# A change to a kernel

A Trainium2 kernel in raw Bass. Each change is traced through the code before it is run; then its result is given, and at the end why.

## The inputs

The reference program's inputs, by name, type and shape:

~~~text
x: float32 [8, 112, 512]
ctx_2048: float32 [8, 375, 512]
mask_Bx1xSxS2_ff0: float32 [8, 1, 112, 375]
L0_xattn_ln1_scale: float32 [512]
L0_xattn_ln1_offset: float32 [512]
L0_xattn_wq1: float32 [512, 2048]
L0_xattn_bq1: float32 [2048]
L0_xattn_wk1: float32 [512, 2048]
L0_xattn_bk1: float32 [2048]
L0_xattn_wv1: float32 [512, 2048]
L0_xattn_bv1: float32 [2048]
L0_xattn_wo1: float32 [2048, 512]
L0_xattn_bo1: float32 [512]
L0_xattn_bias_k1: float32 [1, 1, 16, 128]
L0_xattn_bias_v1: float32 [1, 1, 16, 128]
L0_xattn_ln2_scale: float32 [512]
L0_xattn_ln2_offset: float32 [512]
L0_xattn_wq2: float32 [512, 2048]
L0_xattn_bq2: float32 [2048]
L0_xattn_wk2: float32 [512, 2048]
L0_xattn_bk2: float32 [2048]
L0_xattn_wv2: float32 [512, 2048]
L0_xattn_bv2: float32 [2048]
L0_xattn_wo2: float32 [2048, 512]
L0_xattn_bo2: float32 [512]
L0_xattn_bias_k2: float32 [1, 1, 16, 128]
L0_xattn_bias_v2: float32 [1, 1, 16, 128]
L0_xattn_ln_mlp_scale: float32 [512]
L0_xattn_ln_mlp_offset: float32 [512]
L0_xattn_w_fc1: float32 [512, 2048]
L0_xattn_b_fc1: float32 [2048]
L0_xattn_w_fc2: float32 [2048, 512]
L0_xattn_b_fc2: float32 [512]
L1_xattn_Wq: float32 [512, 512]
L1_xattn_bq: float32 [512]
L1_xattn_Wk: float32 [512, 128]
L1_xattn_bk: float32 [128]
L1_xattn_Wv: float32 [512, 128]
L1_xattn_bv: float32 [128]
L1_xattn_Wo: float32 [512, 512]
L1_xattn_bo: float32 [512]
L1_xattn_gamma: float32 [512]
L1_xattn_beta: float32 [512]
~~~

## The kernel

This version passes the check below. Parts that the changes do not touch are left out, as marked.

~~~python
from contextlib import ExitStack
import numpy as np
import concourse.bass as bass
from concourse import mybir
from concourse.alu_op_type import AluOpType as ALU
F32 = mybir.dt.float32
F32R = mybir.dt.float32r
ACT = mybir.ActivationFunctionType
AX = mybir.AxisListType
P = 128
B, S, D = 8, 112, 512
T = 375
T1 = T + 1
C = D // P
LAYERS = 2
H, HD = 16, 128
G = 4
HG = H // G
TILES = [(0, 128), (128, 128), (256, T1 - 256)]
NT = len(TILES)
# ... lines 21 to 23 left out
KV, HS = 8, 16
# ... lines 25 to 29 left out
SETS = LAYERS * G
BODIES = SETS * B
MLP_BLOCK = SETS * 4
LAST_BLOCK = MLP_BLOCK + 2 * MG
SCALE0 = float(HD) ** -0.5
SCALE1 = float(HS) ** -0.5
# ... lines 36 to 42 stand in the diff
P_FC1 = P_NORM + 3 * 2 * C
P_BK1 = P_FC1 + F // P
P_ALL = P_BK1 + 1
def build(nc, x_d, ctx_d, mask_d, w_d, wkv_d, par_d, pick_d, rows_d, wrow_d, gb_d, out_d, stop_after=None):
    st = ExitStack()
    with st:
# ... lines 49 to 56 left out
        x_sb = sb("x_sb", [S, B, D])
        hT = sb("hT", [P, C, B, S])
        w_split = sb("w_split", [P, 4, 2, 4 * D], F32R)
        w_raw = sb("w_raw", [P, 2, 4 * D])
        ctx_raw = sb("ctx_raw", [P, 2, C, T])
# ... lines 62 to 73 left out
        kbias_s = sb("kbias_s", [P, 2, H], F32R)
        v_all = sb("v_all", [P, 2 * NT * D])
        v_sb = v_all[:, :].rearrange("p (s i n) -> p s i n", s=2, i=NT)
        q_sb = sb("q_sb", [S, D])
# ... lines 78 to 84 stand in the diff
        wrow = sb("wrow", [P, 3, D])
        bo_bc = sb("bo_bc", [S, D])
        stats = sb("stats", [S, B, 6])
        mv = sb("mv", [S, B, 2])
# ... lines 89 to 93 left out
        wkv_raw = w_raw[:, 0, 0:2 * C * P].rearrange("p (k c n) -> p k c n", k=2, c=C)
# ... lines 95 to 101 left out
        VW = NT * KV * 2 * HS
        v_wide = v_all[:, 0:2 * VW].rearrange("p (s i k n) -> p s i k n", s=2, i=NT, k=KV)
        PT = NT * J * S
        raw = w_raw[:, :, :].rearrange("p s n -> p (s n)")
# ... lines 106 to 108 left out
        pT1 = [[free[k].rearrange("p (i n) -> p i n", i=NT) for k in order]
# ... lines 110 to 120 left out
        x_loaded, par_loaded, out_stored, consts = sem("x_loaded"), sem("par_loaded"), sem("out_stored"), sem("consts")
        waited = sem("waited")
        ctx_loaded = [sem("ctx_loaded0"), sem("ctx_loaded1")]
        w_loaded = [sem("w_loaded0"), sem("w_loaded1")]
        mask_loaded = [sem("mask_loaded0"), sem("mask_loaded1")]
        bo_loaded, wrow_loaded, gb_loaded, wkv_loaded = sem("bo_loaded"), sem("wrow_loaded"), sem("gb_loaded"), sem("wkv_loaded")
        pick_loaded = sem("pick_loaded")
        by_sp = {n: sem(n) for n in ("rows_loaded0", "rows_loaded1")}
        rows_loaded = list(by_sp.values())
        by_pe = {n: sem(n) for n in ("q_mm", "qt_mm", "k_mm", "s_mm", "t_mm", "pv_mm", "v_mm", "y_mm", "ht_mm",
                                     "fc1_mm", "fc2_mm", "vc_mm", "kc_mm", "s1_mm", "t1_mm", "pv1_mm",
                                     "pick_mm", "z_mm")}
# ... lines 133 to 145 stand in the diff
            for s in sems.values():
                eng.sem_inc(s, CREDIT)
        def settle(eng):
            eng.sem_inc(waited, 1)
        def w_of(kind, lo):
            return w_split[:, kind, lo, :].rearrange("p (c n) -> p c n", c=4)
        WV, WQ, WK, WO = range(4)
        W1, W2 = 0, 1
        LQ, LO = 0, 1
        block = st.enter_context(nc.Block())
        @block.sync
        def _(sp):
            def context(n, b, slot):
# ... lines 159 to 169 stand in the diff
                with sp.Fori(0, G) as g:
                    w = lay * G + g
                    sp.wait_ge(q_out, w * B + CREDIT)
                    sp.wait_ge(v_out, w * B * NT + CREDIT)
                    sp.wait_ge(v_row, w * B + CREDIT)
                    sp.dma_start(wrow[:, :, :], wrow_d[w].partition_broadcast(P)).then_inc(wrow_loaded, 16)
                    for j in range(2, 6):
                        sp.wait_ge(w_lo, 16 * w + 4 * (j - 1) + CREDIT)
                        sp.dma_start(w_raw[:, j % 2, :], w_d[4 * w + j]).then_inc(w_loaded[j % 2], 16)
                    with sp.Fori(0, B // 2 - 1) as bp:
                        for bb in range(2):
                            context(w * B + 2 * bp + bb + 2, 2 * bp + bb + 2, bb)
                    for bb in range(2):
                        context(w * B + B + bb, bb, bb)
            if stop_after == "L0":
                sp.wait_ge(y_add, BODIES + CREDIT)
                sp.dma_start(out_d.rearrange("b s d -> s b d"), x_sb[:, :, :]).then_inc(out_stored, 16)
                sp.wait_ge(out_stored, 16)
                for s in range(2):
                    sp.wait_ge(ctx_loaded[s], 16 * (BODIES // 2 + 1))
                    sp.wait_ge(w_loaded[s], 16 * (MLP_BLOCK // 2 + 1))
                return
            sp.wait_ge(bo_add, LAYERS * B + CREDIT)
            sp.dma_start(bo_bc[:, :], rows_d[LAYERS, :].partition_broadcast(S)).then_inc(bo_loaded, 16)
            with sp.Fori(0, MG) as m:
                for j in range(2):
                    sp.wait_ge(w_lo, 4 * (MLP_BLOCK + 2 * m + j + 1) + CREDIT)
                    sp.dma_start(w_raw[:, j, :], w_d[MLP_BLOCK + 2 * m + j + 2]).then_inc(w_loaded[j], 16)
            sp.wait_ge(bo_add, (LAYERS + 1) * B + CREDIT)
            sp.dma_start(bo_bc[:, :], rows_d[LAYERS + 1, :].partition_broadcast(S)).then_inc(bo_loaded, 16)
            sp.dma_start(wrow[:, :, :], wrow_d[SETS].partition_broadcast(P)).then_inc(wrow_loaded, 16)
            for s in range(2):
                sp.dma_start(mask_sb[:, s, :], mask_d[s]).then_inc(mask_loaded[s], 16)
            sp.wait_ge(w_lo, 4 * (LAST_BLOCK + 1) + CREDIT)
            sp.dma_start(wkv_raw, wkv_d).then_inc(wkv_loaded, 16)
            sp.wait_ge(hm_lo, 2 * C + CREDIT)
            sp.dma_start(pick_raw, pick_d).then_inc(pick_loaded, 16)
            def keys_of(i):
                sp.wait_ge(k1_lo, i + 1 + CREDIT)
                for k in range(KV):
                    kv = ORDER[k]
                    sp.wait_ge(kh_out, KV * i + k - 1 + CREDIT)
                    for part in range(4):
                        first = kv % 2 * 4 * HS + part * HS
                        sp.dma_start(k_rows[k % 2][first:first + HS, :], f32(kh_s[kv * HS:(kv + 1) * HS, part % 2, 1:T1])
                                     ).then_inc(rows_loaded[k % 2], 16)
            sp.wait_ge(w_lo, 4 * (LAST_BLOCK + 2) + CREDIT)
# ... lines 217 to 229 left out
            for b in range(B):
                sp.wait_ge(fin, b + 1 + CREDIT)
                sp.dma_start(out_d[b], x_sb[:, b, :]).then_inc(out_stored, 16)
            sp.wait_ge(out_stored, 16 * B)
        @block.gpsimd
        def _(pool):
# ... lines 236 to 240 left out
            for s in range(2):
                pool.memset(f32(ctx_s[:, s, :, :, 0:1]), 0.0).then_inc(consts, 1)
                pool.memset(p_sb[:, s, T1:NT * P], 0.0).then_inc(consts, 1)
            def add_bias_rows(times):
                pool.wait_ge(bo_loaded, (times + 1) * 16)
                for b in range(B):
                    pool.wait_ge(hn_out, times * B + b + 1 + CREDIT)
                    pool.tensor_tensor(x_sb[:, b, :], x_sb[:, b, :], bo_bc[:, :], ALU.add).then_inc(bo_add, 1)
            def body(n, bb, g):
                pool.wait_ge(v_out, NT * n + 1 + CREDIT)
                settle(pool)
                pool.tensor_copy(v_sb[0:1, bb, 0, :], wrow[0:1, 2, :]).then_inc(v_row, 1)
                for h in range(HG):
                    pool.wait_ge(s_mm, HG * n + h - 1 + CREDIT)
                    settle(pool)
                    pool.tensor_copy(kT_s[:, h % 2, :, 0:1], f32(kbias_s[:, :, bass.ds(g * HG + h, 1)])).then_inc(k_col, 1)
            with pool.Fori(0, LAYERS) as lay:
                add_bias_rows(lay)
                pool.wait_ge(kbias, 2 * lay + 2 + CREDIT)
                settle(pool)
                with pool.Fori(0, G) as g:
                    w = lay * G + g
                    pool.wait_ge(wrow_loaded, (w + 1) * 16)
# ... lines 264 to 271 left out
            pool.wait_ge(g_lo, MG * FT * 2 + CREDIT)
            pool.memset(f32(own[:, 0:at[1]]), 0.0).then_inc(wide_zero, 1)
            pool.memset(v_all[:, 0:2 * VW], 0.0).then_inc(wide_zero, 1)
            for s in range(2 * J):
                pool.memset(p_sb[:, s, T:NT * P], 0.0).then_inc(wide_zero, 1)
            def take_x(b):
                pool.wait_ge(ht_mm, (LAYERS + 1) * B + b + CREDIT)
                settle(pool)
                pool.tensor_copy(xb_sb.unsqueeze(1), x_sb[:, bass.ds(b, 1), :]).then_inc(x_taken, 1)
                pool.tensor_tensor(x_sb[:, bass.ds(b, 1), :], x_sb[:, bass.ds(b, 1), :], bo_bc[:, :].unsqueeze(1),
                                   ALU.add).then_inc(bo_add, 1)
            pool.wait_ge(bo_loaded, (LAYERS + 2) * 16)
            pool.wait_ge(m_add, MG * B + CREDIT)
            take_x(0)
            def context_lo(i, slot):
                pool.wait_ge(ctx_hi, BODIES + i + 1 + CREDIT)
                settle(pool)
                pool.tensor_tensor(ctx_s[:, slot, 1, :, 1:T1], ctx_raw[:, slot], f32(ctx_s[:, slot, 0, :, 1:T1]),
                                   ALU.subtract).then_inc(ctx_lo, 1)
            def keys_out(i, ks, ctxs):
                for k in ks:
                    kv = ORDER[k]
                    rows = slice(kv % 2 * 4 * HS, (kv % 2 + 1) * 4 * HS)
                    if kv % 2:
                        pool.wait_ge(kh_out, KV * i + k + CREDIT)
                        pool.wait_ge(ctx_lo, BODIES + ctxs + CREDIT)
# ... lines 298 to 300 left out
                    settle(pool)
# ... lines 302 to 307 left out
            with pool.Fori(0, B // 2 - 1) as t:
# ... lines 309 to 311 left out
                    keys_out(i + 1, range(0, 4), i + 2)
                    context_lo(i + 2, bb)
                    keys_out(i + 1, range(4, KV), i + 3)
            keys_out(B - 1, range(KV), B)
# ... lines 316 to 322 stand in the diff
                    cols = slice(c * D, (c + 1) * D)
                    act.activation(w_split[:, kind, 0, cols], w_raw[:, slot, cols], ACT.Copy).then_inc(w_hi, 1)
            def split_context(n, slot, loads):
                act.wait_ge(ctx_loaded[slot], 16 * loads)
                act.wait_ge(k_mm, HG * (n - 1) + CREDIT)
                act.activation(ctx_s[:, slot, 0, :, 1:T1], ctx_raw[:, slot], ACT.Copy).then_inc(ctx_hi, 1)
            def split_h(n, b):
                act.wait_ge(q_mm, n + CREDIT)
                settle(act)
                act.activation(hb_s[:, 0], hT[:, :, b, :], ACT.Copy).then_inc(hb_hi, 1)
            def key_hi(n, h, lay, g):
                act.wait_ge(k_mm, HG * n + h + 1 + CREDIT)
                act.wait_ge(s_mm, HG * n + h - 1 + CREDIT)
                settle(act)
                act.activation(kT_s[:, h % 2, 0, 1:T1], k_ps[h % 2][:, 1:T1], ACT.Identity,
                               bias=par[:, bass.ds(lay * P_LAYER + P_BK + g * HG + h, 1)]).then_inc(k_hi, 1)
            def exps(n, h):
                act.wait_ge(max_done, HG * n + h + 1 + CREDIT)
# ... lines 341 to 343 left out
            def probs_out(n, h):
                act.wait_ge(t_mm, HG * n + h + 1 + CREDIT)
                act.wait_ge(pv_mm, HG * n + h - 1 + CREDIT)
                act.activation(pT_sb[:, h % 2, :], t_ps[:, 0:NT * S], ACT.Copy).then_inc(pt_out, 1)
            def heads_hi(n):
                act.wait_ge(pv_mm, HG * (n + 1) + CREDIT)
                act.wait_ge(y_mm, n + CREDIT)
                act.activation(oT_s[:, 0], o_ps[:, 0:HG * S].rearrange("p (h q) -> p h q", h=HG),
                               ACT.Copy).then_inc(o_hi, 1)
            def queries_hi(n, bk, scale):
# ... lines 354 to 383 stand in the diff
                    act.wait_ge(ht_mm, times * B + 2 * i + 1 + CREDIT)
                    settle(act)
                    for c in range(C):
                        cols = a_ps[:, c * S:(c + 1) * S]
                        if par_at is None:
                            act.activation(hT[:, c, 2 * i, :], cols, ACT.Copy).then_inc(ht_even, 1)
                        else:
# ... lines 391 to 417 stand in the diff
            input_out(LAYERS, P_NORM + LAYERS * 2 * C)
            act.wait_ge(ht_even, B * C // 2 * (LAYERS + 1) + CREDIT)
            act.wait_ge(ht_odd, B * C // 2 * (LAYERS + 1) + CREDIT)
            act.wait_ge(y_mm, BODIES + CREDIT)
            for c in range(C):
                for half in range(2):
# ... lines 424 to 429 stand in the diff
                        k = half * FT + f
                        cols = slice(half * HB * S, (half + 1) * HB * S)
                        act.wait_ge(fc1_mm, 2 * FT * m + k + 1 + CREDIT)
                        act.wait_ge(g_lo, 2 * FT * m + k - 1 + CREDIT)
                        settle(act)
                        act.activation(gelu[:, k % 2, :], bank[k % 4][:, 0:HB * S], ACT.Gelu,
                                       bias=par[:, bass.ds(P_FC1 + m * FT + f, 1)]).then_inc(gelu_done, 1)
                        act.wait_ge(gelu_done, 2 * FT * m + k + 1 + CREDIT)
                        act.activation(g_s[:, 0, f, cols], gelu[:, k % 2, :], ACT.Copy).then_inc(g_hi, 1)
                split_block(W1, 0, MLP_BLOCK // 2 + m + 2)
                act.wait_ge(fc2_mm, B * (m + 1) + CREDIT)
                split_block(W2, 1, MLP_BLOCK // 2 + m + 2)
# ... lines 442 to 447 left out
            def split_context1(i, slot, loads):
                act.wait_ge(ctx_loaded[slot], 16 * loads)
                act.wait_ge(kc_mm, i - 1 + CREDIT)
                act.activation(ctx_s[:, slot, 0, :, 1:T1], ctx_raw[:, slot], ACT.Copy).then_inc(ctx_hi, 1)
            def input_hi(i):
                act.wait_ge(ht_mm, (LAYERS + 1) * B + i + 1 + CREDIT)
                act.wait_ge(q_mm, BODIES + i + CREDIT)
                act.activation(hb_s[:, 0], b_ps[:, 0:C * S].rearrange("p (c q) -> p c q", c=C), ACT.Copy).then_inc(hb_hi, 1)
            def keys1_hi(i):
                act.wait_ge(kc_mm, i + 1 + CREDIT)
                act.wait_ge(kh_out, KV * i + CREDIT)
                act.activation(kh_s[:, 0, 1:T1], c_ps[:, 1:T1], ACT.Identity, bias=par[:, P_BK1:P_BK1 + 1]).then_inc(k1_hi, 1)
# ... lines 460 to 470 left out
            def probs1_out(i, slot, k, t):
                if t == 0:
                    act.wait_ge(pv1_mm, 2 * i + SLOT_FREE[k] + CREDIT)
                act.wait_ge(t1_mm, NT * (KV * i + k) + t + 1 + CREDIT)
                act.activation(pT1[slot][k][:, t, :], t1_ps[t][:, 0:J * S], ACT.Copy).then_inc(pt1_out, 1)
            def sums_wide(i, slot, last):
                act.wait_ge(z1_inv, i + 1 + CREDIT)
                act.wait_ge(qt_mm, BODIES + i + (1 if last else 2) + CREDIT)
                act.activation(rz_wide, zsum1[:, slot].unsqueeze(3).broadcast_to([S, J, KV, HS]), ACT.Copy).then_inc(z_wide, 1)
            def sums_out(i):
                act.wait_ge(z_mm, i + 1 + CREDIT)
                act.wait_ge(o_lo, BODIES + i + CREDIT)
                act.activation(on_sb[:, :], b_ps[:, 0:J * S], ACT.Copy).then_inc(z_out, 1)
            def heads1_hi(i):
                act.wait_ge(o_norm, i + 1 + CREDIT)
                act.wait_ge(y_mm, BODIES + i + CREDIT)
# ... lines 487 to 535 left out
        def _(pe):
# ... lines 537 to 545 left out
            def values(n, i, slot, w, part=None):
                first, rows = TILES[i]
                if i == 0:
                    pe.wait_ge(ctx_lo, n + 1 + CREDIT)
                    pe.wait_ge(w_lo, 16 * w + 4 + CREDIT)
                out = (a_ps, b_ps, a_ps)[i]
                if i == 2 and (part is None or 0 in part):
                    pe.wait_ge(v_out, NT * n + 1 + CREDIT)
                mm = product(out[0:rows, :], [
                    (lambda l, c=c: ctx_s[:, slot, l, c, first:first + rows], lambda l, c=c: w_of(WV, l)[:, c, :])
                    for c in range(C)], part)
                if part is None or C - 1 in part:
                    mm.then_inc(v_mm, 1)
            def queries(n, kind):
                pe.wait_ge(hb_lo, n + 1 + CREDIT)
                product(a_ps[0:S, :], [(lambda l, c=c: hb_s[:, l, c, :], lambda l, c=c: w_of(kind, l)[:, c, :])
                                       for c in range(C)]).then_inc(q_mm, 1)
            def queries_turn(n, out):
                pe.wait_ge(q_out, n + 1 + CREDIT)
# ... lines 565 to 567 left out
            def keys(n, h, slot):
                pe.wait_ge(k_lo, HG * n + h - 1 + CREDIT)
# ... lines 570 to 572 left out
            def scores(n, h):
                pe.wait_ge(qt_lo, n + 1 + CREDIT)
                pe.wait_ge(k_lo, HG * n + h + 1 + CREDIT)
# ... lines 576 to 578 left out
            def probs_turn(n, h):
                pe.wait_ge(p_norm, HG * n + h + 1 + CREDIT)
                pe.wait_ge(pt_out, HG * n + h + CREDIT)
                for t in range(NT):
                    mm = pe.transpose(t_ps[:, t * S:(t + 1) * S], p_sb[:, h % 2, t * P:(t + 1) * P], ident[0:S, 0:S])
                mm.then_inc(t_mm, 1)
            def head_out(n, h, slot):
                pe.wait_ge(pt_out, HG * n + h + 1 + CREDIT)
                if h == 0:
                    pe.wait_ge(v_out, NT * (n + 1) + CREDIT)
                    pe.wait_ge(v_row, n + 1 + CREDIT)
                    pe.wait_ge(o_lo, n + CREDIT)
                for t, (_, rows) in enumerate(TILES):
                    mm = pe.matmul(o_ps[:, h * S:(h + 1) * S], v_sb[0:rows, slot, t, h * P:(h + 1) * P],
                                   pT_sb[0:rows, h % 2, t * S:(t + 1) * S], start=(t == 0), stop=(t == NT - 1))
                mm.then_inc(pv_mm, 1)
            def project(n, kind, bk=b_ps):
# ... lines 596 to 602 stand in the diff
                queries(n, WQ)
                pe.wait_ge(w_lo, 16 * w + 12 + CREDIT)
                keys(n, 0, bb)
                pe.wait_ge(y_add, n + CREDIT)
                queries_turn(n, b_ps)
                keys(n, 1, bb)
                scores(n, 0)
                keys(n, 2, bb)
                scores(n, 1)
                probs_turn(n, 0)
                keys(n, 3, bb)
# ... lines 614 to 635 stand in the diff
                for b in range(B):
                    pe.wait_ge(hn_out, times * B + b + 1 + CREDIT)
                    if b % 2:
                        pe.wait_ge(ht_odd, C * (times * B // 2 + b // 2) + CREDIT)
                    else:
                        pe.wait_ge(ht_even, C * (times * B // 2 + b // 2) + CREDIT)
                    for c in range(C):
# ... lines 643 to 663 stand in the diff
            with pe.Fori(0, MG) as m:
                pe.wait_ge(w_lo, 4 * (MLP_BLOCK + 2 * m + 1) + CREDIT)
                for half in range(2):
                    for f in range(FT):
                        k = half * FT + f
                        cols = slice(half * HB * S, (half + 1) * HB * S)
                        if k < FT * 2:
                            pe.wait_ge(hm_lo, 2 * C + CREDIT)
# ... lines 672 to 675 left out
                pe.wait_ge(w_lo, 4 * (MLP_BLOCK + 2 * m + 2) + CREDIT)
                for b in range(B):
                    pe.wait_ge(g_lo, 2 * FT * m + (FT if b < HB else 2 * FT) + CREDIT)
                    pe.wait_ge(m_add, B * m + b - 1 + CREDIT)
                    product(bank[4 + b % 2][0:S, :], [
                        (lambda l, f=f: g_s[:, l, f, b * S:(b + 1) * S], lambda l, f=f: w_of(W2, l)[:, f, :])
                        for f in range(FT)]).then_inc(fc2_mm, 1)
            pe.wait_ge(ht_even, B * C // 2 * (LAYERS + 1) + CREDIT)
            pe.wait_ge(ht_odd, B * C // 2 * (LAYERS + 1) + CREDIT)
# ... lines 685 to 690 left out
            def keys1(i, slot):
                pe.wait_ge(y_add, BODIES + i - 1 + CREDIT)
                pe.wait_ge(ctx_lo, BODIES + i + 1 + CREDIT)
                product(c_ps[:, 0:T1], [(lambda l, c=c: wk1_s[:, l, c, :], lambda l, c=c: ctx_s[:, slot, l, c, :])
                                        for c in range(C)]).then_inc(kc_mm, 1)
            def queries1(i):
                pe.wait_ge(hb_lo, BODIES + i + 1 + CREDIT)
                product(b_ps[0:S, :], [(lambda l, c=c: hb_s[:, l, c, :], lambda l, c=c: w_of(LQ, l)[:, c, :])
                                       for c in range(C)]).then_inc(q_mm, 1)
            def values1(i, slot, loads):
                pe.wait_ge(k1_lo, i + 1 + CREDIT)
                pe.wait_ge(ctx_loaded[slot], 16 * loads)
# ... lines 703 to 708 left out
            def pick_pair(i, c):
                if c == 0:
                    pe.wait_ge(qt_lo, BODIES + i + 1 + CREDIT)
# ... lines 712 to 715 left out
                for l in range(2):
                    first = c * P + 2 * HS * (1 - l)
# ... lines 718 to 813 left out
            pe.wait_ge(w_lo, 4 * (LAST_BLOCK + 2) + 1 + CREDIT)
# ... lines 815 to 817 left out
            values1(0, 0, BODIES // 2 + 1)
            queries_turn(BODIES, b_ps)
# ... lines 820 to 828 left out
            with pe.Fori(0, B // 2 - 1) as t:
                for bb in range(2):
                    body1(2 * t + bb, bb, BODIES // 2 + t + 1 + bb, False)
            for bb in range(2):
                body1(B - 2 + bb, bb, BODIES // 2 + B // 2, bb == 1)
# ... lines 834 to 840 stand in the diff
            def split_block(kind, slot, blocks, chunks=range(4)):
                for c in chunks:
                    cols = slice(c * D, (c + 1) * D)
                    low(w_split[:, kind, 0, cols], w_split[:, kind, 1, cols], w_raw[:, slot, cols], w_hi, 4 * blocks + c + 1, w_lo)
            def split_context(n, slot):
                low(ctx_s[:, slot, 0, :, 1:T1], ctx_s[:, slot, 1, :, 1:T1], ctx_raw[:, slot], ctx_hi, n + 1, ctx_lo)
            def split_h(n, b):
                low(hb_s[:, 0], hb_s[:, 1], hT[:, :, b, :], hb_hi, n + 1, hb_lo)
            def add_out(n, b, bk=b_ps):
                dve.wait_ge(y_mm, n + 1 + CREDIT)
                dve.tensor_tensor(x_sb[:, b, :], x_sb[:, b, :], bk[0:S, :], ALU.add).then_inc(y_add, 1)
            def queries_out(n, bk=a_ps):
                dve.wait_ge(q_mm, n + 1 + CREDIT)
                dve.tensor_tensor(q_sb[:, :], bk[0:S, :], wrow[0:S, 0, :], ALU.add).then_inc(q_out, 1)
            def queries_lo(n, bk, scale):
                dve.wait_ge(qt_hi, n + 1 + CREDIT)
                dve.scalar_tensor_tensor(qT_s[:, 1], bk[:, 0:HG * S].rearrange("p (h q) -> p h q", h=HG), scale,
                                         f32(qT_s[:, 0]), ALU.mult, ALU.subtract).then_inc(qt_lo, 1)
            def value_out(n, i, slot):
                dve.wait_ge(v_mm, NT * n + i + 1 + CREDIT)
                if i == 0:
                    dve.wait_ge(pv_mm, HG * (n - 1) + CREDIT)
                rows = TILES[i][1]
                dve.tensor_tensor(v_sb[0:rows, slot, i, :], (a_ps, b_ps, a_ps)[i][0:rows, :], wrow[0:rows, 1, :],
                                  ALU.add).then_inc(v_out, 1)
            def key_lo(n, h, lay, g):
                dve.wait_ge(k_hi, HG * n + h + 1 + CREDIT)
                dve.scalar_tensor_tensor(kT_s[:, h % 2, 1, 1:T1], k_ps[h % 2][:, 1:T1],
                                         par[:, bass.ds(lay * P_LAYER + P_BK + g * HG + h, 1)],
                                         f32(kT_s[:, h % 2, 0, 1:T1]), ALU.add, ALU.subtract).then_inc(k_lo, 1)
            def row_max(n, h):
                dve.wait_ge(s_mm, HG * n + h + 1 + CREDIT)
                dve.tensor_reduce(nmax[:, 0, h:h + 1], s_ps[h % 2][0:S, 0:T1], AX.X, ALU.max, negate=True).then_inc(max_done, 1)
            def normalise(n, h):
                dve.wait_ge(exp_done, HG * n + h + 1 + CREDIT)
                dve.reciprocal(rz[:, 0, h:h + 1], zsum[:, 0, h:h + 1]).then_inc(z_inv, 1)
                dve.wait_ge(z_inv, HG * n + h + 1 + CREDIT)
                dve.tensor_scalar(p_sb[:, h % 2, 0:T1], p_sb[:, h % 2, 0:T1], rz[:, 0, h:h + 1], None,
                                  ALU.mult).then_inc(p_norm, 1)
            def heads_lo(n):
# ... lines 881 to 936 stand in the diff
                dve.wait_ge(ht_mm, times * B + b - 1 + CREDIT)
                dve.tensor_scalar(hn[:, b % 2, :], x_sb[:, b, :], mv[:, b, 0:1], rstd[:, 2, b:b + 1],
                                  ALU.subtract, ALU.mult).then_inc(hn_out, 1)
            def input_odd(times, b, par_at):
                dve.wait_ge(ht_mm, times * B + b + 1 + CREDIT)
                for c in range(C):
                    cols = b_ps[:, c * S:(c + 1) * S]
                    if par_at is None:
                        dve.tensor_copy(hT[:, c, b, :], cols).then_inc(ht_odd, 1)
# ... lines 946 to 986 stand in the diff
            input_norm(LAYERS, P_NORM + LAYERS * 2 * C)
            for c in range(C):
                for half in range(2):
# ... lines 990 to 995 stand in the diff
                    for f in range(FT):
                        k = half * FT + f
                        cols = slice(half * HB * S, (half + 1) * HB * S)
                        low(g_s[:, 0, f, cols], g_s[:, 1, f, cols], gelu[:, k % 2, :], g_hi, 2 * FT * m + k + 1, g_lo)
                for b in range(B):
                    if b == 2:
                        split_block(W1, 0, MLP_BLOCK + 2 * m + 2)
                    dve.wait_ge(fc2_mm, B * m + b + 1 + CREDIT)
                    dve.tensor_tensor(x_sb[:, b, :], x_sb[:, b, :], bank[4 + b % 2][0:S, :], ALU.add).then_inc(m_add, 1)
                split_block(W2, 1, MLP_BLOCK + 2 * m + 3)
            low(wk1_s[:, 0].rearrange("p c n -> p (c n)"), wk1_s[:, 1].rearrange("p c n -> p (c n)"),
                wkv_raw[:, 0].rearrange("p c n -> p (c n)"), w_hi, 4 * (LAST_BLOCK + 2) + 1, w_lo)
            def values1_out(i, slot):
                dve.wait_ge(vc_mm, i + 1 + CREDIT)
                dve.wait_ge(pv1_mm, 2 * i - 2 + CREDIT)
                for t in range(NT):
                    rows = P if t < NT - 1 else T - (NT - 1) * P
# ... lines 1013 to 1024 left out
            def masked(i, slot, k, js=range(J)):
                dve.wait_ge(t1_mm, NT * (KV * i + k - 1) + CREDIT)
# ... lines 1027 to 1035 left out
            def probs1_odd(i, slot, k):
                dve.wait_ge(pv1_mm, 2 * i + SLOT_FREE[k] + CREDIT)
                dve.wait_ge(t1_mm, NT * (KV * i + k) + 2 + CREDIT)
# ... lines 1039 to 1046 left out
            def heads1_lo(i):
                low(oT_s[:, 0], oT_s[:, 1], on_sb[:, :].rearrange("p (j q) -> p j q", j=J), o_hi, BODIES + i + 1, o_lo)
# ... lines 1049 to 1059 left out
            def body1(i, slot, loads, last):
                if last:
                    for k in range(2, KV):
                        if k == 7:
                            sums_inverse(i, slot)
                        step(i, slot, k, following=k + 2 < KV)
                    heads1_norm(i)
# ... lines 1067 to 1072 stand in the diff
                step(i, slot, 4, soon=lambda: queries_lo(BODIES + i + 1, b_ps, SCALE1))
                step(i, slot, 5, soon=lambda: values1_out(i + 1, 1 - slot))
                dve.wait_ge(mask_loaded[1 - slot], 16 * B // 2 if loads is None else 16 * (loads - 1 + slot))
                step(i, slot, 6)
                sums_inverse(i, slot)
                step(i, slot, 7)
# ... lines 1079 to 1084 stand in the diff
            queries_out(BODIES, b_ps)
            dve.wait_ge(wide_zero, 2 + CREDIT)
            values1_out(0, 0)
            queries_lo(BODIES, b_ps, SCALE1)
# ... lines 1089 to 1092 left out
            step(0, 0, 1)
            with dve.Fori(0, B // 2 - 1) as t:
                for bb in range(2):
                    body1(2 * t + bb, bb, t + 2, False)
# ... lines 1097 to 1103 stand in the diff
                                  ALU.subtract, ALU.mult).then_inc(m_add, 1)
                dve.wait_ge(m_add, B * MG + 2 * b + 1 + CREDIT)
                dve.tensor_tensor(x_sb[:, b, :], x_sb[:, b, :], gb[:, 0, :], ALU.mult).then_inc(m_add, 1)
                dve.wait_ge(m_add, B * MG + 2 * b + 2 + CREDIT)
                dve.tensor_tensor(x_sb[:, b, :], x_sb[:, b, :], gb[:, 1, :], ALU.add).then_inc(fin, 1)
def lay_out(a):
# ... lines 1110 to 1114 left out
    for i in range(LAYERS):
        for g in range(G):
# ... lines 1117 to 1125 left out
    par = []
# ... lines 1127 to 1140 left out
    last = np.zeros((3, D), np.float32)
    last[0] = by_j(f["L1_xattn_bq"])
# ... lines 1143 to 1160 left out
~~~

## The check

Each version is built for the chip and then run in the instruction-level simulator with its race detector on. The run must end, and the outputs must be finite and agree with the reference within bounds. A version can fail by a data race, a semaphore race, a deadlock, NaN or inf, wrong values, a read of memory that it has not written, or a refusal by the build. The simulator fills memory that was never written with NaN and refuses most reads of bytes that still belong to an earlier tile.

## Change 1, to the kernel above

~~~diff
--- before.py
+++ after.py
@@ -36,7 +36,7 @@
 EPS0, EPS1 = 1e-5, 1e-6
 CREDIT = 8
 FIRST = 0
-LN_STEPS = 2 * B + 6
+LN_STEPS = B + 6
 PASSES = ((0, 0), (0, 1), (1, 0))
 P_BK, P_BIASK, P_LAYER = 0, H, 2 * H
 P_NORM = LAYERS * P_LAYER
@@ -78,7 +78,7 @@
         p_sb = sb("p_sb", [S, 2 * J, NT * P])
         kh_s = sb("kh_s", [P, 2, T1], F32R)
         pT_sb = f32(kh_s[:, :, :].rearrange("p l t -> p (l t)"))[:, 0:2 * NT * S].rearrange("p (s n) -> p s n", s=2)
-        hn = v_sb[0:S, 0, 0:2, :]
+        hn = v_sb[0:S, 1, 0:2, :]
         gelu = v_sb[:, 0, 0:2, 0:HB * S]
         ident = sb("ident", [P, P])
         par = sb("par", [P, P_ALL])
@@ -133,13 +133,13 @@
         by_act = {n: sem(n) for n in ("w_hi", "ctx_hi", "hb_hi", "qt_hi", "k_hi", "exp_done", "pt_out", "o_hi", "root",
                                       "ht_even", "hm_hi", "gelu_done", "g_hi", "k1_hi", "exp1", "pt1_out", "qh_out", "z_out", "z_wide", "pick_out")}
         by_dve = {n: sem(n) for n in ("w_lo", "ctx_lo", "hb_lo", "q_out", "qt_lo", "k_lo", "max_done", "z_inv", "p_norm",
-                                      "v_out", "o_lo", "y_add", "ln_step", "hn_out", "ht_odd", "kbias", "hm_lo", "g_lo",
+                                      "v_out", "o_lo", "y_add", "ln_step", "row_step", "hn_out", "ht_odd", "kbias", "hm_lo", "g_lo",
                                       "vc_out", "k1_lo", "rmax1", "nmax1", "z1_inv", "pt1_odd", "o_norm", "m_add", "fin")}
         by_pool = {n: sem(n) for n in ("k_col", "v_row", "bo_add", "pool_step", "wide_zero", "x_taken", "kh_out")}
         q_mm, qt_mm, k_mm, s_mm, t_mm, pv_mm, v_mm, y_mm, ht_mm, fc1_mm, fc2_mm, vc_mm, kc_mm, s1_mm, t1_mm, pv1_mm, pick_mm, z_mm = by_pe.values()
         (w_hi, ctx_hi, hb_hi, qt_hi, k_hi, exp_done, pt_out, o_hi, root, ht_even, hm_hi, gelu_done, g_hi, k1_hi, exp1,
          pt1_out, qh_out, z_out, z_wide, pick_out) = by_act.values()
-        (w_lo, ctx_lo, hb_lo, q_out, qt_lo, k_lo, max_done, z_inv, p_norm, v_out, o_lo, y_add, ln_step, hn_out, ht_odd,
+        (w_lo, ctx_lo, hb_lo, q_out, qt_lo, k_lo, max_done, z_inv, p_norm, v_out, o_lo, y_add, ln_step, row_step, hn_out, ht_odd,
          kbias, hm_lo, g_lo, vc_out, k1_lo, rmax1, nmax1, z1_inv, pt1_odd, o_norm, m_add, fin) = by_dve.values()
         k_col, v_row, bo_add, pool_step, wide_zero, x_taken, kh_out = by_pool.values()
         def credit(eng, sems):
@@ -159,11 +159,12 @@
                 sp.wait_ge(ctx_lo, n - 1 + CREDIT)
                 sp.dma_start(ctx_raw[:, slot], ctx_d[b]).then_inc(ctx_loaded[slot], 16)
             credit(sp, by_sp)
+            sp.dma_start(ctx_raw[:, 0], ctx_d[0]).then_inc(ctx_loaded[0], 16)
+            sp.dma_start(w_raw[:, 0, :], w_d[0]).then_inc(w_loaded[0], 16)
+            sp.dma_start(par[:, :], par_d).then_inc(par_loaded, 16)
             sp.dma_start(x_sb[:, :, :], x_d.rearrange("b s d -> s b d")).then_inc(x_loaded, 16)
-            sp.dma_start(par[:, :], par_d).then_inc(par_loaded, 16)
-            for s in range(2):
-                sp.dma_start(ctx_raw[:, s], ctx_d[s]).then_inc(ctx_loaded[s], 16)
-                sp.dma_start(w_raw[:, s, :], w_d[s]).then_inc(w_loaded[s], 16)
+            sp.dma_start(w_raw[:, 1, :], w_d[1]).then_inc(w_loaded[1], 16)
+            sp.dma_start(ctx_raw[:, 1], ctx_d[1]).then_inc(ctx_loaded[1], 16)
             with sp.Fori(0, LAYERS) as lay:
                 sp.wait_ge(bo_add, lay * B + CREDIT)
                 sp.dma_start(bo_bc[:, :], rows_d[lay, :].partition_broadcast(S)).then_inc(bo_loaded, 16)
@@ -316,7 +317,6 @@
         @block.scalar
         def _(act):
             credit(act, by_act)
-            act.wait_ge(par_loaded, 16)
             def split_block(kind, slot, loads, chunks=range(4)):
                 act.wait_ge(w_loaded[slot], loads * 16)
                 for c in chunks:
@@ -354,30 +354,31 @@
                 act.wait_ge(qt_mm, n + 1 + CREDIT)
                 act.activation(qT_s[:, 0], bk[:, 0:HG * S].rearrange("p (h q) -> p h q", h=HG), ACT.Copy,
                                scale=scale).then_inc(qt_hi, 1)
-            def body(n, bb, b, lay, g, w, loads, last):
+            def body(n, bb, b, lay, g, w, loads, last=False, last_group=False):
                 split_context(n + 1, 1 - bb, loads)
+                if last:
+                    act.wait_ge(v_mm, NT * (n + 1) + CREDIT)
+                    split_block(WV, 0, 2 * w + 3)
                 key_hi(n, 0, lay, g)
                 queries_hi(n, b_ps, SCALE0)
                 key_hi(n, 1, lay, g)
-                if not last:
-                    split_h(n + 1, b + 1)
+                if not last_group:
+                    split_h(n + 1, 0 if last else b + 1)
                 exps(n, 0)
                 key_hi(n, 2, lay, g)
                 exps(n, 1)
                 probs_out(n, 0)
                 key_hi(n, 3, lay, g)
-                if last:
-                    split_block(WV, 0, 2 * w + 3)
+                if last and not last_group:
+                    split_block(WQ, 1, 2 * w + 3)
                 probs_out(n, 1)
                 exps(n, 2)
                 probs_out(n, 2)
                 exps(n, 3)
                 probs_out(n, 3)
                 heads_hi(n)
-                if last:
-                    split_block(WQ, 1, 2 * w + 3)
             def norm(times):
-                act.wait_ge(ln_step, LN_STEPS * times + 2 * B + 1 + CREDIT)
+                act.wait_ge(ln_step, LN_STEPS * times + B + 1 + CREDIT)
                 act.activation(rstd[:, 1, :], rstd[:, 0, :], ACT.Sqrt).then_inc(root, 1)
             def input_out(times, par_at):
                 for i in range(B // 2):
@@ -391,27 +392,31 @@
                             act.activation(hT[:, c, 2 * i, :], cols, ACT.Identity,
                                            scale=par[:, bass.ds(par_at + c, 1)],
                                            bias=par[:, bass.ds(par_at + C + c, 1)]).then_inc(ht_even, 1)
+            def group(lay, g, last_group):
+                w = lay * G + g
+                split_block(WK, 0, 2 * w + 2)
+                act.wait_ge(y_mm, B * w + CREDIT)
+                split_block(WO, 1, 2 * w + 2)
+                with act.Fori(0, B // 2 - 1) as bp:
+                    t = w * (B // 2) + bp
+                    for bb in range(2):
+                        body(2 * t + bb, bb, 2 * bp + bb, lay, g, w, t + 1 + bb)
+                t = w * (B // 2) + B // 2 - 1
+                for bb in range(2):
+                    body(2 * t + bb, bb, B - 2 + bb, lay, g, w, t + 1 + bb, bb == 1, bb == 1 and last_group)
             split_context(0, 0, 1)
             split_block(WV, 0, 1)
-            split_block(WQ, 1, 1)
+            act.wait_ge(par_loaded, 16)
             with act.Fori(0, LAYERS) as lay:
                 norm(lay)
                 input_out(lay, P_NORM + lay * 2 * C)
-                with act.Fori(0, G) as g:
-                    w = lay * G + g
-                    split_block(WK, 0, 2 * w + 2)
-                    act.wait_ge(ht_even, B * C // 2 * (lay + 1) + CREDIT)
-                    act.wait_ge(ht_odd, B * C // 2 * (lay + 1) + CREDIT)
-                    split_h(w * B, 0)
-                    act.wait_ge(y_mm, B * w + CREDIT)
-                    split_block(WO, 1, 2 * w + 2)
-                    with act.Fori(0, B // 2 - 1) as bp:
-                        t = w * (B // 2) + bp
-                        for bb in range(2):
-                            body(2 * t + bb, bb, 2 * bp + bb, lay, g, w, t + 1 + bb, False)
-                    t = w * (B // 2) + B // 2 - 1
-                    for bb in range(2):
-                        body(2 * t + bb, bb, B - 2 + bb, lay, g, w, t + 1 + bb, bb == 1)
+                act.wait_ge(ht_even, B * C // 2 * (lay + 1) + CREDIT)
+                act.wait_ge(ht_odd, B * C // 2 * (lay + 1) + CREDIT)
+                split_h(lay * BODIES // 2, 0)
+                split_block(WQ, 1, 2 * G * lay + 1)
+                with act.Fori(0, G - 1) as g:
+                    group(lay, g, False)
+                group(lay, G - 1, True)
             if stop_after == "L0":
                 return
             norm(LAYERS)
@@ -424,6 +429,7 @@
                     cols = slice(half * HB * S, (half + 1) * HB * S)
                     act.activation(hm_s[:, 0, c, cols], hT[:, c, half * HB:(half + 1) * HB, :].rearrange("p b q -> p (b q)"),
                                    ACT.Copy).then_inc(hm_hi, 1)
+            split_block(W2, 1, MLP_BLOCK // 2 + 1)
             with act.Fori(0, MG) as m:
                 for half in range(2):
                     for f in range(FT):
@@ -596,7 +602,8 @@
                 pe.wait_ge(o_lo, n + 1 + CREDIT)
                 product(bk[0:S, :], [(lambda l, h=h: oT_s[:, l, h, :], lambda l, h=h: w_of(kind, l)[:, h, :])
                                        for h in range(HG)]).then_inc(y_mm, 1)
-            def body(n, bb, w, last):
+            def body(n, bb, w, last=False, last_group=False):
+                nxt = w + 1 if last else w
                 if bb == 0:
                     pe.wait_ge(w_lo, 16 * w + 8 + CREDIT)
                 pe.wait_ge(v_out, NT * (n + 1) + CREDIT)
@@ -614,22 +621,22 @@
                 head_out(n, 0, bb)
                 probs_turn(n, 1)
                 scores(n, 2)
-                if not last:
-                    values(n + 1, 0, 1 - bb, w)
+                if not last_group:
+                    values(n + 1, 0, 1 - bb, nxt)
                 head_out(n, 1, bb)
                 probs_turn(n, 2)
                 scores(n, 3)
-                if not last:
-                    values(n + 1, 1, 1 - bb, w)
+                if not last_group:
+                    values(n + 1, 1, 1 - bb, nxt)
                 head_out(n, 2, bb)
                 probs_turn(n, 3)
-                if not last:
-                    values(n + 1, 2, 1 - bb, w, range(0, 1))
+                if not last_group:
+                    values(n + 1, 2, 1 - bb, nxt, range(0, 1))
                 head_out(n, 3, bb)
-                if not last:
-                    values(n + 1, 2, 1 - bb, w, range(1, C))
+                if not last_group:
+                    values(n + 1, 2, 1 - bb, nxt, range(1, C))
                 pe.wait_ge(w_lo, 16 * w + 16 + CREDIT)
-                if not last:
+                if not last_group:
                     pe.wait_ge(v_out, NT * (n + 1) + 2 + CREDIT)
                 project(n, WO)
             def turn_input(times):
@@ -643,21 +650,26 @@
                         mm = pe.transpose((a_ps, b_ps)[b % 2][:, c * S:(c + 1) * S], hn[:, b % 2, c * P:(c + 1) * P],
                                           ident[0:S, 0:S])
                     mm.then_inc(ht_mm, 1)
+            def group(w, last_group):
+                with pe.Fori(0, B // 2 - 1) as bp:
+                    for bb in range(2):
+                        body(w * B + 2 * bp + bb, bb, w)
+                for bb in range(2):
+                    body(w * B + B - 2 + bb, bb, w, bb == 1, bb == 1 and last_group)
             with pe.Fori(0, LAYERS) as lay:
+                w = lay * G
+                values(w * B, 0, 0, w)
+                pe.wait_ge(y_add, w * B + CREDIT)
+                values(w * B, 1, 0, w)
+                values(w * B, 2, 0, w)
+                pe.wait_ge(v_out, NT * (w * B + 1) + CREDIT)
                 turn_input(lay)
-                with pe.Fori(0, G) as g:
-                    w = lay * G + g
-                    pe.wait_ge(ht_even, B * C // 2 * (lay + 1) + CREDIT)
-                    pe.wait_ge(ht_odd, B * C // 2 * (lay + 1) + CREDIT)
-                    values(w * B, 0, 0, w)
-                    pe.wait_ge(y_add, w * B + CREDIT)
-                    values(w * B, 1, 0, w)
-                    values(w * B, 2, 0, w)
-                    with pe.Fori(0, B // 2 - 1) as bp:
-                        for bb in range(2):
-                            body(w * B + 2 * bp + bb, bb, w, False)
-                    for bb in range(2):
-                        body(w * B + B - 2 + bb, bb, w, bb == 1)
+                pe.wait_ge(ht_even, B * C // 2 * (lay + 1) + CREDIT)
+                pe.wait_ge(ht_odd, B * C // 2 * (lay + 1) + CREDIT)
+                settle(pe)
+                with pe.Fori(0, G - 1) as g:
+                    group(lay * G + g, False)
+                group(lay * G + G - 1, True)
             if stop_after == "L0":
                 return
             turn_input(LAYERS)
@@ -834,7 +846,6 @@
         @block.vector
         def _(dve):
             credit(dve, by_dve)
-            dve.wait_ge(par_loaded, 16)
             def low(out_hi, out_lo, full, s_hi, count, s_lo):
                 dve.wait_ge(s_hi, count + CREDIT)
                 dve.tensor_tensor(out_lo, full, f32(out_hi), ALU.subtract).then_inc(s_lo, 1)
@@ -881,56 +892,61 @@
                 dve.wait_ge(o_hi, n + 1 + CREDIT)
                 dve.tensor_tensor(oT_s[:, 1], o_ps[:, 0:HG * S].rearrange("p (h q) -> p h q", h=HG), f32(oT_s[:, 0]),
                                   ALU.subtract).then_inc(o_lo, 1)
-            def body(n, bb, b, lay, g, w, last):
+            def row_stats(b):
+                dve.bn_stats(stats[:, b, :], x_sb[:, b, :]).then_inc(row_step, 1)
+            def body(n, bb, b, lay, g, w, last=False, last_group=False):
                 split_context(n + 1, 1 - bb)
                 queries_out(n)
+                if last:
+                    split_block(WV, 0, 4 * w + 4)
                 key_lo(n, 0, lay, g)
                 queries_lo(n, b_ps, SCALE0)
                 key_lo(n, 1, lay, g)
                 row_max(n, 0)
-                if not last:
-                    split_h(n + 1, b + 1)
+                if not last_group:
+                    split_h(n + 1, 0 if last else b + 1)
                 normalise(n, 0)
                 key_lo(n, 2, lay, g)
                 row_max(n, 1)
                 normalise(n, 1)
                 key_lo(n, 3, lay, g)
                 row_max(n, 2)
-                if last:
-                    split_block(WV, 0, 4 * w + 4)
+                if last and not last_group:
+                    split_block(WQ, 1, 4 * w + 5)
                 normalise(n, 2)
-                if not last:
+                if not last_group:
+                    if last:
+                        dve.wait_ge(wrow_loaded, 16 * (w + 2))
                     value_out(n + 1, 0, 1 - bb)
                 row_max(n, 3)
                 normalise(n, 3)
-                if not last:
+                if not last_group:
                     value_out(n + 1, 1, 1 - bb)
                 heads_lo(n)
-                if not last:
+                if not last_group:
                     value_out(n + 1, 2, 1 - bb)
-                else:
-                    split_block(WQ, 1, 4 * w + 5)
                 add_out(n, b)
-            def norm(times, eps, first_batch_wait=None):
+                dve.wait_ge(y_add, n + 1 + CREDIT)
+                settle(dve)
+                row_stats(b)
+            def norm(times, eps, calls):
                 base = LN_STEPS * times
+                dve.wait_ge(row_step, calls + CREDIT)
+                settle(dve)
                 for b in range(B):
-                    dve.bn_stats(stats[:, b, :], x_sb[:, b, :]).then_inc(ln_step, 1)
-                for b in range(B):
-                    dve.wait_ge(ln_step, base + b + 1 + CREDIT)
-                    settle(dve)
                     dve.bn_aggr(mv[:, b, :], stats[:, b, :]).then_inc(ln_step, 1)
-                dve.wait_ge(ln_step, base + 2 * B + CREDIT)
+                dve.wait_ge(ln_step, base + B + CREDIT)
                 dve.tensor_scalar(rstd[:, 0, :], mv[:, :, 1], eps, None, ALU.add).then_inc(ln_step, 1)
                 dve.wait_ge(root, times + 1 + CREDIT)
                 dve.reciprocal(rstd[:, 2, :], rstd[:, 1, :]).then_inc(ln_step, 1)
                 r, a, v = rstd[:, 2, :], rstd[:, 1, :], rstd[:, 0, :]
-                dve.wait_ge(ln_step, base + 2 * B + 2 + CREDIT)
+                dve.wait_ge(ln_step, base + B + 2 + CREDIT)
                 dve.tensor_tensor(a, r, r, ALU.mult).then_inc(ln_step, 1)
-                dve.wait_ge(ln_step, base + 2 * B + 3 + CREDIT)
+                dve.wait_ge(ln_step, base + B + 3 + CREDIT)
                 dve.tensor_tensor(a, a, v, ALU.mult).then_inc(ln_step, 1)
-                dve.wait_ge(ln_step, base + 2 * B + 4 + CREDIT)
+                dve.wait_ge(ln_step, base + B + 4 + CREDIT)
                 dve.tensor_scalar(a, a, -0.5, 1.5, ALU.mult, ALU.add).then_inc(ln_step, 1)
-                dve.wait_ge(ln_step, base + 2 * B + 5 + CREDIT)
+                dve.wait_ge(ln_step, base + B + 5 + CREDIT)
                 dve.tensor_tensor(r, r, a, ALU.mult).then_inc(ln_step, 1)
                 dve.wait_ge(ln_step, base + LN_STEPS + CREDIT)
             def normed(times, b):
@@ -946,41 +962,50 @@
                     else:
                         dve.tensor_scalar(hT[:, c, b, :], cols, par[:, bass.ds(par_at + c, 1)],
                                           par[:, bass.ds(par_at + C + c, 1)], ALU.mult, ALU.add).then_inc(ht_odd, 1)
-            def input_norm(times, par_at):
-                norm(times, EPS0)
+            def input_norm(times, par_at, between=None):
+                norm(times, EPS0, B + times * BODIES // 2)
                 for b in range(B):
+                    if between:
+                        between(b)
                     normed(times, b)
                     if b % 2 == 0 and b:
                         input_odd(times, b - 1, par_at)
                 input_odd(times, B - 1, par_at)
+            def group(lay, g, last_group):
+                w = lay * G + g
+                split_block(WK, 0, 4 * w + 2)
+                split_block(WO, 1, 4 * w + 3)
+                dve.wait_ge(bo_add, B * (lay + 1) + CREDIT)
+                settle(dve)
+                with dve.Fori(0, B // 2 - 1) as bp:
+                    for bb in range(2):
+                        body(w * B + 2 * bp + bb, bb, 2 * bp + bb, lay, g, w)
+                for bb in range(2):
+                    body(w * B + B - 2 + bb, bb, B - 2 + bb, lay, g, w, bb == 1, bb == 1 and last_group)
             split_context(0, 0)
             split_block(WV, 0, 0)
-            split_block(WQ, 1, 1)
             dve.wait_ge(x_loaded, 16)
+            for b in range(B):
+                row_stats(b)
+            dve.wait_ge(par_loaded, 16)
             with dve.Fori(0, LAYERS) as lay:
-                dve.wait_ge(y_add, lay * (BODIES // 2) + CREDIT)
-                input_norm(lay, P_NORM + lay * 2 * C)
+                first = lay * (BODIES // 2)
+                def values_between(b):
+                    if b == 0:
+                        dve.wait_ge(wrow_loaded, 16 * (lay * G + 1))
+                    if b < NT:
+                        value_out(first, b, 0)
+                dve.wait_ge(y_add, first + CREDIT)
+                input_norm(lay, P_NORM + lay * 2 * C, values_between)
                 dve.wait_ge(k_col, lay * (BODIES // 2) * HG + CREDIT)
                 bias_k = par[:, bass.ds(lay * P_LAYER + P_BIASK, H)]
                 dve.tensor_copy(kbias_s[:, 0, :], bias_k).then_inc(kbias, 1)
                 low(kbias_s[:, 0, :], kbias_s[:, 1, :], bias_k, kbias, 2 * lay + 1, kbias)
-                with dve.Fori(0, G) as g:
-                    w = lay * G + g
-                    split_block(WK, 0, 4 * w + 2)
-                    split_h(w * B, 0)
-                    dve.wait_ge(wrow_loaded, 16 * (w + 1))
-                    value_out(w * B, 0, 0)
-                    split_block(WO, 1, 4 * w + 3, range(0, 2))
-                    value_out(w * B, 1, 0)
-                    split_block(WO, 1, 4 * w + 3, range(2, 4))
-                    value_out(w * B, 2, 0)
-                    dve.wait_ge(bo_add, B * (lay + 1) + CREDIT)
-                    settle(dve)
-                    with dve.Fori(0, B // 2 - 1) as bp:
-                        for bb in range(2):
-                            body(w * B + 2 * bp + bb, bb, 2 * bp + bb, lay, g, w, False)
-                    for bb in range(2):
-                        body(w * B + B - 2 + bb, bb, B - 2 + bb, lay, g, w, bb == 1)
+                split_h(first, 0)
+                split_block(WQ, 1, 4 * G * lay + 1)
+                with dve.Fori(0, G - 1) as g:
+                    group(lay, g, False)
+                group(lay, G - 1, True)
             if stop_after == "L0":
                 return
             dve.wait_ge(y_add, BODIES + CREDIT)
@@ -990,6 +1015,7 @@
                     cols = slice(half * HB * S, (half + 1) * HB * S)
                     low(hm_s[:, 0, c, cols], hm_s[:, 1, c, cols],
                         hT[:, c, half * HB:(half + 1) * HB, :].rearrange("p b q -> p (b q)"), hm_hi, 2 * c + half + 1, hm_lo)
+            split_block(W2, 1, MLP_BLOCK + 1)
             dve.wait_ge(bo_add, B * (LAYERS + 1) + CREDIT)
             with dve.Fori(0, MG) as m:
                 for half in range(2):
@@ -1067,6 +1093,9 @@
                     heads1_lo(i)
                     dve.wait_ge(bo_add, B * (LAYERS + 1) + i + 1 + CREDIT)
                     add_out(BODIES + i, i, c_ps)
+                    dve.wait_ge(y_add, BODIES + i + 1 + CREDIT)
+                    settle(dve)
+                    row_stats(i)
                     return
                 step(i, slot, 2, soon=lambda: input_lo(i + 1))
                 step(i, slot, 3, late=lambda: keys1_lo(i + 1), soon=lambda: queries_out(BODIES + i + 1, b_ps))
@@ -1079,6 +1108,9 @@
                 step(i + 1, 1 - slot, 0, late=lambda: heads1_norm(i), soon=lambda: heads1_lo(i))
                 dve.wait_ge(bo_add, B * (LAYERS + 1) + i + 1 + CREDIT)
                 step(i + 1, 1 - slot, 1, late=lambda: add_out(BODIES + i, i, c_ps))
+                dve.wait_ge(y_add, BODIES + i + 1 + CREDIT)
+                settle(dve)
+                row_stats(i)
             input_lo(0)
             keys1_lo(0)
             dve.wait_ge(wrow_loaded, 16 * (SETS + 1))
@@ -1097,7 +1129,7 @@
             for bb in range(2):
                 body1(B - 2 + bb, bb, None, bb == 1)
             dve.wait_ge(y_add, BODIES + B + CREDIT)
-            norm(LAYERS + 1, EPS1)
+            norm(LAYERS + 1, EPS1, B + BODIES + B)
             dve.wait_ge(gb_loaded, 16)
             for b in range(B):
                 dve.tensor_scalar(x_sb[:, b, :], x_sb[:, b, :], mv[:, b, 0:1], rstd[:, 2, b:b + 1],
~~~

### Trace

1. Hunks in order.
- Constants: `LN_STEPS` goes from 2B+6 = 22 to B+6 = 14.
- Buffers: `hn` moves from slot 0 to slot 1 of `v_sb`. A semaphore `row_step` is added to `by_dve` and its unpacking.
- SP: the first loads are reordered.
- ACT and DVE: `par_loaded` waits move later, and the splits of WV, WQ and `hb_s` move into the last body of a group. ACT's `norm` index changes.
- PE: `values` of the next group's first body move into the last body; a layer's first `values` go before `turn_input`.
- DVE: `bn_stats` becomes `row_stats` after each add; `norm` takes a call count; `value_out` runs between `normed` calls.
- MLP: W2 is split after `hm_s`. Final stage: `row_stats(i)` after each `add_out`.

2. `LN_STEPS`. `norm` now issues 8 `bn_aggr`, then eps add, reciprocal and four more: 8+6 = 14. ACT waits `LN_STEPS * times + B + 1`, the eps add. The later waits at B+2 to B+5 each follow the matching increment. Norms run with times 0, 1, 2, 3, so bases are 0, 14, 28, 42, and the counts agree.

3. `row_step`. It sits at the same position in the dict and the tuple, and gets its credit with `by_dve`. Calls: 8 at the start, 32 per layer, 8 in the final stage. `B + times * BODIES // 2` gives 8, 40, 72; the final `B + BODIES + B` is 80. All match. `times * B // 2` on a loop variable was already used in `turn_input`, so the form is not new.

4. Are the statistics of the right rows? Pool adds `bo_bc` after `hn_out`, bodies then add projections, and the fourth group's body b runs `add_out`, `wait_ge(y_add, n + 1 + CREDIT)`, `row_stats(b)`. Row b is final there. Earlier groups' values are overwritten. In the last stage `bo_add` is waited before `add_out`, and `y_add` BODIES+i+1 precedes `row_stats(i)`. MLP additions precede these. `stats` is read by `bn_aggr` only after `row_step` reaches all calls.

   A rewrite of `stats[:, b, :]` eight bodies later comes after DVE has waited on `y_add` from later DVE instructions; the Trainium skill's PSUM page calls VectorE's queue strict FIFO. The `bn_aggr` reads precede the wait on `base + LN_STEPS`.

5. `hn` in slot 1. Layer 1: the last reader of slot 1 is `head_out` of body 31, ahead of `y_mm` 32 on PE, and DVE waits `y_add` 32 before `input_norm`. Pool's `v_row` 32 was waited by that `head_out`. Body 32's values go to slot 0, tiles 0 to 2, disjoint from `hn`. Slot 1 is next written by `value_out(33, ...)`, after `input_odd` of batch 7 waited `ht_mm` for all eight transposes. Pool's `v_row` for 33 waits `v_out` 100. For the MLP, `gelu` lies in slot 0, and the `v_all` memset waits for the last `g_lo`, far behind the transposes.

6. First loads. `ctx_loaded[0]`, `w_loaded[0]`, `ctx_loaded[1]`, `w_loaded[1]` each receive one 16, as before. `par` is first read by DVE's `input_odd` or ACT's `input_out`, both after the moved waits. `x_sb` is read after `x_loaded`.

7. Block order on `w_lo`. Layer 0: WV is block 0, WQ block 1 after `split_h`, then WK 2, WO 3 in `group`, WV 4 and WQ 5 in body 7. ACT runs the same order. Group 3 splits block 16 in its last body, and block 17 at layer 1's start: `4 * G * lay + 1` = 17, with ACT's load count 2*4+1 = 9, the ninth load of slot 1. Group 7 splits block 32, which is W1 (kind 0); block 33 comes from `split_block(W2, 1, MLP_BLOCK + 1)`, load count 17. Then 34 and 35 in the loop. Order and counts agree.

8. May WV be overwritten in the last body? ACT waits `v_mm` NT*(n+1), so all products with the old WV are complete; the low half follows `w_hi`. WQ: `queries_hi(n)` has waited `qt_mm` n+1, which follows `queries(n)`. WK: `key_hi(n, 3)` waited its `k_mm`. WO waits `y_mm` B*w. W2 comes after ACT's `y_mm` BODIES. None overwrites a live block.

9. Does SP deadlock over `wrow`? Take w = 0, body 7. DVE waits `wrow_loaded` 32 before `value_out(8, 0, 0)`. SP first ends group 0: `context(9)` needs `ctx_lo` count 8, reached in body 6. Then it needs `q_out` 8 (body 7's second DVE step), `v_out` 24 (body 6) and `v_row` 8, for which pool's body 7 needs `v_out` 22. All precede DVE's wait. These three waits also cover every old read of `wrow`. Pool's next `v_row` waits both `wrow_loaded` and `v_out` 25. The load completes without a cycle.

10. PE in body 7: `values(8, 0, 0, 1)` waits `w_lo` 20, and DVE splits block 4 right after `queries_out(7)`, giving 20. It also waits `ctx_lo` 9, from `split_context(8)` at the body's head. ACT's `v_mm` 24 was issued in body 6. `project(7)` waits `v_out` 26 before reusing `b_ps`. Body 8 waits `w_lo` 24, met by block 5, and `v_out` 27. ACT's WO split waits `y_mm` 8, which needs only `o_lo` from `heads_lo(7)`; DVE reaches its own wait for WO afterwards. The chain moves forward.

11. Layer start. PE: values 0 to `a_ps`, 1 to `b_ps`, 2 to `a_ps` after `v_out` +1; then `wait_ge(v_out, NT * (w * B + 1) + CREDIT)` before the transposes. DVE: `value_out` 0, normed 0, 1, normed 1, then `value_out` 2. Normed 1 waits `ht_mm` times*B+0, already met. Normed 2 waits the first transpose, which needs `v_out` 3, already issued by DVE. No circle. `turn_input` then touches banks whose readers are done, and `queries` waits `ht_even` and `ht_odd` first. DVE's `wrow_loaded` 16*(lay*G+1) needs counts reached in the preceding layer and SP's `bo_add` lay*B, also past.

    Column 0 of `ctx_s` is written by pool under `consts`; PE's wait on that lies outside the printed lines, perhaps in 537 to 545, and none was removed.

12. `hb_s`. `split_h(8, 0)` in body 7 waits `q_mm` 8, the last reading of `hb_s`; `hT` still holds this layer's rows. At layer 1, `split_h(32, 0)` waits `q_mm` 32 and both `ht` counts. The last group skips it, so one split per body remains. DVE follows through `hb_hi`.

13. MLP. `fc1` waits `w_lo` 132 (block 32), `fc2` 136 (block 33, split before the `m` loop). SP's reload of slot 1 waits 136. The new operands are SBUF fp32 on DVE; `bn_stats` over 512 columns was used before, and a dynamic b on `x_sb` already occurs in `add_out`.

14. Weighing: no cycle, wrong count or unordered access appears. The riskiest new access is `value_out` reading `wrow` and writing slot 0 at a group boundary, closed by `dve.wait_ge(wrow_loaded, 16 * (w + 2))` with SP's `v_row` wait, and `hn` beside it, closed by its slot. The residual risks are unseen lines and the repeated `stats` write. The forecast is a pass.

Verdict before the run: it passes the check (chance of passing: 82 in 100).

### Result

The version passed the check.

## Why change 1 passed

A near version failed with a data race:

~~~text
RaceCondition: Single-core race (core 0)
READ(x_sb) without proper synchronization with prior op WRITE(x_sb) which is DVE instruction #94, but this READ is only synchronized with DVE instructions through #92.
Prior Instruction I-7683 : DVE TensorTensor out=[dt.float32@x_sb_set:R[DVE_tmp_7688][[4096, 112], [1, 512]]] in=[dt.float32@x_sb_set:R[DVE_tmp_7688][[4096, 112], [1, 512]], dt.float32@bank7_set:[[512, 112], [1, 512]]] op=AluOpType.add  update:S[y_add]++1
Current Instruction I-7690 : DVE BNStats out=[dt.float32@stats_set:R[DVE_tmp_7695][[48, 112], [1, 6]]] in=[dt.float32@x_sb_set:R[DVE_tmp_7688][[4096, 112], [1, 512]]]  update:S[row_step]++1
~~~

From that version to this one:

~~~diff
--- before.py
+++ after.py
@@ -927,4 +927,6 @@
                     value_out(n + 1, 2, 1 - bb)
                 add_out(n, b)
+                dve.wait_ge(y_add, n + 1 + CREDIT)
+                settle(dve)
                 row_stats(b)
             def norm(times, eps, calls):
@@ -1092,4 +1094,6 @@
                     dve.wait_ge(bo_add, B * (LAYERS + 1) + i + 1 + CREDIT)
                     add_out(BODIES + i, i, c_ps)
+                    dve.wait_ge(y_add, BODIES + i + 1 + CREDIT)
+                    settle(dve)
                     row_stats(i)
                     return
@@ -1105,4 +1109,6 @@
                 dve.wait_ge(bo_add, B * (LAYERS + 1) + i + 1 + CREDIT)
                 step(i + 1, 1 - slot, 1, late=lambda: add_out(BODIES + i, i, c_ps))
+                dve.wait_ge(y_add, BODIES + i + 1 + CREDIT)
+                settle(dve)
                 row_stats(i)
             input_lo(0)
~~~

The place where it could most easily have broken is the new pair on one engine: `add_out` writes `x_sb[:, b, :]` and `row_stats(b)` reads the same row with `bn_stats` straight after. What keeps it right is `dve.wait_ge(y_add, n + 1 + CREDIT)` between them, on the increment that the add itself carries; the final stage has the same with `BODIES + i + 1`.

The near version lacks that wait and the `settle(dve)` after it at all three sites. Its message names the pair: DVE TensorTensor, add, into `x_sb` with `update:S[y_add]++1`, then DVE BNStats reading `x_sb`, "only synchronized with DVE instructions through #92" while the write is #94. The message names a single add, the one that reads `bank7_set`, so one of the three sites is shown failing; the others were not run separately.

The rule comes from the skill's VectorE page: the DRAIN does not make a same-engine read-after-write safe; a semaphore does. The message shows that the race detector does not accept queue order there either. What `settle` contributes apart from the wait is not shown by any run.

In the old kernel `bn_stats` stood in `norm`, behind waits on `y_add` such as `dve.wait_ge(y_add, lay * (BODIES // 2) + CREDIT)`.

On a chip. No chip run of this version is shown, and a pass in the simulator leaves that open.

The trace in hindsight. The forecast was right. Step 4 decided it, citing `y_add` BODIES+i+1 before `row_stats(i)`; for the bodies it quoted the wait, but took it as proof of the right rows and never stated the same-engine hazard. Step 14 therefore ranked `wrow` and `hn` as riskiest, while the near run points at `x_sb`.

Step 4's "Earlier groups' values are overwritten" by a second `bn_stats` is argued through waits on `y_add` from later DVE instructions joined to strict FIFO; the result settles step 14's doubt about the repeated `stats` write for the checker.

Step 1 is wrong on one point: the splits of WV and WQ already stood in the last body of a group. The change moves them earlier in that body, and takes the last group's second split (WQ, or W2 for the MLP) out of it; only the split of `hb_s` moves in. Step 10's "needs only `o_lo`" leaves out `v_out` 26, which the same step names and which DVE issues before `heads_lo(7)`, so its conclusion stands. Step 11 rests on left-out lines for the wait on `consts`, and says so. Step 12's `hb_s` count and step 7's blocks recount correctly.

To carry over. When a change moves a VectorE read directly behind the VectorE instruction that writes the same bytes, look for a wait or an explicit drain between them that covers that writer, such as a wait on its own increment; queue order is not enough.
